# A change to a kernel

A Trainium2 kernel in raw Bass. Each change is traced through the code before it is run; then its result is given, and at the end why.

## The inputs

From the reference program:

~~~python
kernel_name = 'mk_conv_preact_d2_conv_nhwc1024_r4_ba72b6'
~~~

The reference program's inputs, by name, type and shape:

~~~text
x: float32 [8, 16, 16, 256]
L0_conv_w_qkv0: float32 [256, 768]
L0_conv_w_out0: float32 [256, 256]
L0_conv_w_qkv1: float32 [256, 768]
L0_conv_w_out1: float32 [256, 256]
L1_conv_Wq: float32 [256, 256]
L1_conv_bq: float32 [256]
L1_conv_Wk: float32 [256, 256]
L1_conv_bk: float32 [256]
L1_conv_Wv: float32 [256, 256]
L1_conv_bv: float32 [256]
L1_conv_Wo: float32 [256, 256]
L1_conv_bo: float32 [256]
L1_conv_sigma: float32 [1]
~~~

## The kernel

This version passes the check below. Parts that the changes do not touch are left out, as marked.

~~~python
import concourse.bass as bass
from concourse import mybir
from contextlib import ExitStack
FP32 = mybir.dt.float32
FP32R = mybir.dt.float32r
INT32 = mybir.dt.int32
ALU = mybir.AluOpType
ACT = mybir.ActivationFunctionType
AX = mybir.AxisListType
BATCHES, SIDE, DIM = 8, 16, 256
TOKENS = SIDE * SIDE
P = 128
TT = TOKENS // P
CC = DIM // P
HEAD = 16
GROUP = 8
EPS = 1e-5
QUAD = 32
QUADS = P // QUAD
TILES = 2 * TT
PAIR = 32
PAIRS = P // PAIR
FOUR = 2 * PAIR
HALVES = P // FOUR
SEQS = P // SIDE
NEAR = SEQS // HALVES
FAR = 1.0e30
FEW = 2
WIDE = DIM + 2
def tile_of(n):
    return 1 - n // TT, n % TT
def build(nc, x, w_qkv0, w_out0, w_qkv1, w_out1, wq, bq, wk, bk, wv, bv, wo, bo, sigma, out):
    with ExitStack() as ctx:
        def sb(name, shape, dt=FP32):
            return ctx.enter_context(nc.sbuf_tensor(name, shape, dt))
        def sem(name):
            return ctx.enter_context(nc.semaphore(name))
# ... lines 38 to 59 left out
        iota_row = sb("iota_row", [P, 1], INT32)
        iota_j = sb("iota_j", [P, 4, TOKENS], INT32)
        ji = sb("ji", [P, 4, TOKENS])
        part_i = sb("part_i", [P, 4], INT32)
        pi = sb("pi", [P, 4])
        par_i = sb("par_i", [P, 1], INT32)
        head_scale = sb("head_scale", [P, FOUR // HEAD])
        head_i = sb("head_i", [P, 1], INT32)
        head_f = sb("head_f", [P, 1])
        parity = sb("parity", [P, 2])
        ident = sb("ident", [P, P])
        group_avg = sb("group_avg", [P, P])
        block_mask = sb("block_mask", [P, FOUR])
        row_mask = sb("row_mask", [P, P])
        col_mask = sb("col_mask", [P, TT, TOKENS])
        hcol = sb("hcol", [P, TT])
        scratch = sb("scratch", [P, 2, TOKENS])
        gate = sb("gate", [P, 1])
        minus_half = sb("minus_half", [P, CC])
        x_in = sb("x_in", [P, TT, DIM])
        x_res = sb("x_res", [P, TT, DIM])
        moments = [sb(f"moments{k}", [P, CC, 6]) for k in range(2)]
        mv = [sb(f"mv{k}", [P, CC, 2]) for k in range(2)]
        gmean = [sb(f"gmean{k}", [P, CC]) for k in range(2)]
        shift = [sb(f"shift{k}", [P, 2, CC]) for k in range(2)]
# ... lines 85 to 89 left out
        xn_lo = [sb(f"xn_lo{k}", [P, CC, TOKENS], FP32R) for k in range(2)]
        xt_hi = sb("xt_hi", [P, CC, TOKENS], FP32R)
        xt_lo = sb("xt_lo", [P, CC, TOKENS], FP32R)
        k_v = sb("k_v", [P, 2, TT, 2, DIM])
        v_wide = sb("v_wide", [P, 2, TT, NEAR, DIM])
        q = sb("q", [P, 2, CC, TOKENS])
        kv = [sb(f"kv{axis}", [P, HALVES, TT, CC, NEAR, 2, PAIR]) for axis in range(2)]
        o_even = sb("o_even", [P, HALVES, TT * CC, FOUR])
        o_tok = sb("o_tok", [P, 2, TT, DIM])
        o_hi = sb("o_hi", [P, 2, CC, TOKENS], FP32R)
        o_lo = sb("o_lo", [P, 2, CC, TOKENS], FP32R)
        x1 = sb("x1", [P, TT, DIM])
        x1b = sb("x1b", [P, TT, DIM])
        t_hi = sb("t_hi", [P, CC, TOKENS], FP32R)
        t_lo = sb("t_lo", [P, CC, TOKENS], FP32R)
        vp_hi = sb("vp_hi", [P, TT, DIM], FP32R)
# ... lines 106 to 113 left out
        inv_sum = sb("inv_sum", [P, 2, TT])
        row_weights = sb("row_weights", [P, TT, P])
        attn = sb("attn", [P, TT, TOKENS])
        at_hi = sb("at_hi", [P, TT, TT, P], FP32R)
        at_lo = sb("at_lo", [P, TT, TT, P], FP32R)
        y_out = sb("y_out", [P, TT, DIM])
        bank = [ctx.enter_context(nc.psum_tensor(f"bank{i}", [P, 512], FP32)) for i in range(8)]
        trans_bank, stat_bank = bank[0], bank[1]
        kv_bank = bank[2:4]
        qkv_bank = bank[4:6]
        ot_bank = bank[2:4]
        y_bank, t_bank = bank[6], bank[7]
        last_y_bank, last_x_bank, last_t_bank = bank[2], [bank[6], bank[3]], [bank[0], bank[2]]
        last_s_bank, last_at_bank, last_pv_bank = [bank[3], bank[0]], [bank[2], bank[6]], [bank[7], bank[3]]
        o_last = o_even[:, :, :, :].rearrange("p h m a -> p (h m a)").rearrange("p (c n) -> p c n", c=CC)
        t_last, vp_last, at_last, y_last, x1b_last = x_in, x_res, q[:, 0, :, :], q[:, 1, :, :], k_v[:, 0, 0, :, :]
        proj_bank, q_bank = [bank[0], bank[2], bank[4], bank[5]], [bank[7], bank[7]]
        norm_bank = [bank[0], bank[6]]
        first_bank = [bank[0], bank[3]]
        fold_bank, values_fold_bank = bank[7], bank[0]
        xt_first = attn
# ... lines 135 to 139 left out
        iota_done, const_step, consts_ready = sem("iota_done"), sem("const_step"), sem("consts_ready")
# ... lines 141 to 150 left out
        var_ready = [sem(f"var_ready{k}") for k in range(2)]
# ... lines 152 to 157 left out
        kv_proj, kv_taken = sem("kv_proj"), sem("kv_taken")
# ... lines 159 to 162 left out
        kv_masked, kv_masked_act = sem("kv_masked"), sem("kv_masked_act")
        o_even_done, o_done, ot_ready = sem("o_even_done"), sem("o_done"), sem("ot_ready")
# ... lines 165 to 183 left out
        def by_axis(ap, axis):
            return ap.rearrange("p (h w) -> p w h", h=SIDE) if axis == 0 else ap.rearrange("p (h w) -> p h w", h=SIDE)
        LAST = BATCHES - 1
        block = ctx.enter_context(nc.Block())
        @block.sync
        def _(sp):
            def load_x(b):
                sp.dma_start(x_in[:, :, :], x_dram[bass.ds(b, 1), :, :].rearrange("a (t p) d -> p (a t) d", p=P)
                             ).then_inc(x_loaded, 16)
            def load_residual(b):
                sp.dma_start(x_res[:, :, :], x_dram[bass.ds(b, 1), :, :].rearrange("a (t p) d -> p (a t) d", p=P)
                             ).then_inc(res_loaded, 16)
            def store_y(b):
                sp.wait_ge(out_ready, b + 1)
                sp.dma_start(out_dram[bass.ds(b, 1), :, :].rearrange("a (t p) d -> p (a t) d", p=P), y_out[:, :, :]
                             ).then_inc(stored, 16)
# ... lines 200 to 210 left out
            def place_v(b, axis, sequences=range(SEQS)):
                sp.wait_ge(kv_taken, TILES * b + TT * (2 - axis))
                for s in sequences:
                    tokens = slice(s * SIDE, (s + 1) * SIDE)
                    sp.dma_start(v_wide[tokens, axis, :, s % NEAR, :], k_v[tokens, axis, :, 1, :]).then_inc(v_placed[axis], 16)
            def next_x(b):
                sp.wait_ge(xt_ready[0], b)
                load_x(b)
            def next_residual(b):
                sp.wait_ge(x1_ready, b)
                load_residual(b)
            def batch(b, has_prev, next_batches):
                if next_batches >= 2:
                    next_x(b + 2)
                if next_batches >= 1:
                    place_v(b + 1, 1)
                    place_v(b + 1, 0)
                    next_residual(b + 1)
                if has_prev:
                    store_y(b - 1)
            next_x(1)
            sp.wait_ge(v_cleared, 1)
            place_v(0, 1, range(NEAR, SEQS))
            sp.wait_ge(v_cleared, 2)
            place_v(0, 0, range(SEQS - FEW))
            batch(0, False, 2)
            with sp.Fori(1, BATCHES - 2) as b:
                batch(b, True, 2)
            batch(BATCHES - 2, True, 1)
# ... lines 240 to 245 left out
        def _(pool):
            pool.iota(iota_row[:, :], [[0, 1]], base=0, channel_multiplier=1).then_inc(iota_done, 1)
            for i, pattern in ((0, [[1, 256]]), (3, [[1, 32], [0, 8]]), (1, [[1, 16], [0, 16]]), (2, [[0, 16], [1, 16]])):
                pool.iota(iota_j[:, i, :], pattern, base=0, channel_multiplier=0).then_inc(iota_done, 1)
# ... lines 250 to 259 left out
            def inverse_root(k, b):
                pool.wait_ge(var_ready[k], b + 1)
                pool.tensor_tensor(rstd[k][:, :], var_eps[k][:, :], minus_half[:, :], ALU.pow).then_inc(rstd_ready[k], 1)
            pool.memset(minus_half[:, :], -0.5).then_inc(iota_done, 1)
            def clear(axis):
                for t in range(TT):
                    for n in range(0, NEAR, 2):
                        last = pool.memset(v_wide[:, axis, t, n:n + 2, :], 0.0)
                last.then_inc(v_cleared, 1)
# ... lines 269 to 273 left out
            def batch(b, has_prev, has_next):
                if has_next:
                    inverse_root(0, b + 1)
                    turn(b + 1)
                if has_prev:
                    weights(b - 1)
                inverse_root(1, b)
                pool.wait_ge(x1_ready, b + 1)
                pool.wait_ge(out_ready, b)
                if not has_prev:
                    pool.wait_ge(bias_step, 5)
                for t in range(TT):
                    last = pool.tensor_tensor(x1b[:, t, :], x1[:, t, :], bias_out[:, :], ALU.add)
                last.then_inc(x1b_ready, 1)
# ... lines 288 to 306 left out
        def _(act):
# ... lines 308 to 313 left out
            def normalise(k, b):
                act.wait_ge(coef_ready[k], b + 1)
                act.wait_ge(xn_split[k], b - 1 if k == 0 else b)
                if k == 0:
                    act.wait_ge(turned, b)
                for c in range(CC):
                    last = act.activation(xn[k][:, c, :], norm_bank[k][:, c * TOKENS:(c + 1) * TOKENS], ACT.Identity,
                                          bias=nbias[k][:, c:c + 1], scale=rstd[k][:, c:c + 1])
                last.then_inc(xn_ready[k], 1)
            def take_kv(b, i):
                axis, t = tile_of(i)
                src = proj_bank[i]
                act.wait_ge(kv_proj, TILES * b + i + 1)
                act.activation(k_v[:, axis, t, :, :].rearrange("p i d -> p (i d)"), src[:, :], ACT.Copy).then_inc(kv_taken, 1)
            def take_q(b, i, scale=1.0):
                act.wait_ge(q_proj, 2 * b + i + 1)
                act.activation(q[:, 1 - i, :, :].rearrange("p c n -> p (c n)"), q_bank[i][:, :], ACT.Copy, scale=scale).then_inc(q_taken, 1)
            def mask_kv(b, axis):
                act.wait_ge(kv_ready, 2 * b + 2 - axis)
                for head in range(FOUR // HEAD):
                    own = slice(head % 2 * HEAD, (head % 2 + 1) * HEAD)
                    last = act.activation(kv[axis][:, 1, :, :, :, head // 2, own].rearrange("p t c s e -> p (t c s) e"),
                                          kv_bank[1][:, :].rearrange("p (a e) -> p a e", e=PAIR)[:, :, own], ACT.Copy,
                                          scale=head_scale[:, head:head + 1])
                last.then_inc(kv_masked_act, 1)
            def take_even(b, axis):
                act.wait_ge(o_ready, 2 * b + 2 - axis)
                for r in range(HALVES):
                    src = qkv_bank[r][:, :].rearrange("p (m s a) -> p m s a", m=TT * CC, s=2)
                    act.activation(o_even[:, r, :, :], src[:, :, 0, :], ACT.Copy, scale=parity[:, 0:1]).then_inc(o_even_done, 1)
            def split_o(b, axis, banks=ot_bank):
                act.wait_ge(ot_ready, 2 * b + 2 - axis)
                for c in range(CC):
                    last = act.activation(by_axis(o_hi[:, axis, c, :], axis),
                                          banks[1 - axis][:, c * TOKENS:(c + 1) * TOKENS].rearrange("p (s i) -> p s i", s=SIDE), ACT.Copy)
                last.then_inc(o_hi_done, 1)
            def exponentials(b, t):
                act.wait_ge(max_ready, b + 1)
                act.activation(exp_row[:, t, :], log_row[:, t, :], ACT.Exp, bias=neg_max[:, 0, t:t + 1],
                               accum_out=exp_sum[:, 0, t:t + 1])
                act.activation(exp_col[:, t, :], log_col[:, t, :], ACT.Exp, bias=neg_max[:, 1, t:t + 1],
                               accum_out=exp_sum[:, 1, t:t + 1]).then_inc(exp_done, 1)
            def split_attn(b, src=at_bank):
                act.wait_ge(at_ready, b + 1)
                act.activation(at_hi[:, :, :, :].rearrange("p j i q -> p (j i q)"), src[:, :], ACT.Copy).then_inc(at_hi_done, 1)
            def high_t(b):
                act.wait_ge(t_ready, b + 1)
                for c in range(CC):
                    last = act.activation(t_hi[:, c, :], t_bank[:, c * TOKENS:(c + 1) * TOKENS], ACT.Identity, bias=c1[:, c:c + 1])
                last.then_inc(t_hi_done, 1)
            def high_values(b, t):
                act.wait_ge(vp_ready, TT * b + t + 1)
                act.activation(vp_hi[:, t, :], vp_banks[t][:, 0:DIM], ACT.Copy).then_inc(vp_hi_done, 1)
# ... lines 367 to 400 left out
            def high_q(axis):
                act.wait_ge(w_loaded[axis], 32)
                act.activation(wqkv_hi[:, axis, :, 0:DIM], wqkv_in[:, axis, :, 0:DIM], ACT.Copy, scale=DIM ** -0.5)
            def high_kv(axis):
                act.activation(wqkv_hi[:, axis, :, DIM:3 * DIM], wqkv_in[:, axis, :, DIM:3 * DIM], ACT.Copy).then_inc(w_hi_done, 1)
            act.wait_ge(const_step, 1)
            act.activation(head_f[:, :], head_i[:, :], ACT.Copy).then_inc(head_ready, 1)
            def normalise_first():
                act.wait_ge(coef_ready[0], 1)
                act.activation(xn[0][:, 0, :], first_bank[0][:, 0:TOKENS], ACT.Identity,
                               bias=nbias[0][:, 0:1], scale=rstd[0][:, 0:1]).then_inc(xn_ready[0], 1)
            def place_first():
                act.wait_ge(v_cleared, 2)
                act.wait_ge(kv_taken, TT)
                for s in range(NEAR):
                    tokens = slice(s * SIDE, (s + 1) * SIDE)
                    act.dma_start(v_wide[tokens, 1, :, s % NEAR, :], k_v[tokens, 1, :, 1, :]).then_inc(v_placed[1], 16)
            def high_out():
                act.wait_ge(wout_loaded, 32)
                act.activation(wout_hi[:, :, :, :].rearrange("p a c n -> p (a c n)"),
                               wout_in[:, :, :, :].rearrange("p a c n -> p (a c n)"), ACT.Copy).then_inc(w_hi_done, 1)
            def high_fold(dst, step, src=y_bank):
                act.wait_ge(fold_ready, step)
                act.activation(dst[:, :, 0:DIM], src[:, :].rearrange("p (c n) -> p c n", c=CC), ACT.Copy).then_inc(fold_hi_done, 1)
            normalise_first()
            high_q(1)
# ... lines 427 to 474 left out
            for t in range(TT):
                act.wait_ge(vp_ready, TT * LAST + t + 1)
                act.activation(vp_last[:, t, :], vp_banks[t][:, 0:DIM], ACT.Copy).then_inc(last_v_taken, 1)
            for t in range(TT):
                act.wait_ge(last_max, t + 1)
# ... lines 480 to 482 left out
            for t in range(TT):
                act.wait_ge(last_at_ready, t + 1)
                act.activation(at_last[:, t, :], last_at_bank[t][:, 0:TOKENS], ACT.Copy).then_inc(last_at_taken, 1)
        @block.vector
        def _(dve):
            steps = [0]
            def const(inst):
                inst.then_inc(const_step, 1)
                steps[0] += 1
                dve.wait_ge(const_step, steps[0])
            dve.memset(scratch[:, 1, 0:P], 0.0).then_inc(blank_ready, 1)
            dve.wait_ge(iota_done, 1)
            for i, (shift_by, keep) in enumerate(((0, 0x7f), (4, 0x7f), (0, 15), (3, 0x7f))):
                dve.tensor_scalar(part_i[:, i:i + 1], iota_row[:, :], shift_by, keep, ALU.logical_shift_right, ALU.bitwise_and)
            dve.tensor_scalar(head_i[:, :], iota_row[:, :], 4, 3, ALU.logical_shift_right, ALU.bitwise_and)
            const(dve.tensor_scalar(par_i[:, :], iota_row[:, :], 4, 1, ALU.logical_shift_right, ALU.bitwise_and))
            dve.tensor_copy(pi[:, :], part_i[:, :])
            dve.wait_ge(iota_done, 3)
            dve.tensor_copy(ji[:, 0, :], iota_j[:, 0, :])
            const(dve.tensor_copy(ji[:, 3, :], iota_j[:, 3, :]))
            dve.tensor_scalar(ident[:, :], ji[:, 0, 0:P], pi[:, 0:1], None, ALU.is_equal)
            dve.tensor_scalar(group_avg[:, :], ji[:, 3, 0:P], pi[:, 3:4], 1.0 / GROUP, ALU.is_equal, ALU.mult).then_inc(consts_ready, 1)
            def statistics(k, b, banks=None):
                banks = banks or [norm_bank[k]] * CC
                dve.wait_ge(xt_ready[k], b + 1)
# ... lines 508 to 515 left out
            def spread(k, b):
# ... lines 517 to 520 left out
                dve.wait_ge(norm_step[k], 4 * b + 3)
                dve.tensor_tensor(shift[k][:, 1, :], shift[k][:, 0, :], shift[k][:, 0, :], ALU.mult).then_inc(norm_step[k], 1)
                dve.wait_ge(norm_step[k], 4 * b + 4)
                dve.tensor_tensor(shift[k][:, 0, :], shift[k][:, 1, :], mv[k][:, :, 1], ALU.add).then_inc(stat_in[k], 1)
            def variance(k, b):
                dve.wait_ge(stat_sum[k], 2 * b + 2)
                dve.tensor_scalar(var_eps[k][:, :], stat_bank[:, CC:2 * CC], EPS, None, ALU.add).then_inc(var_ready[k], 1)
            def coefficients(k, b):
                dve.wait_ge(rstd_ready[k], b + 1)
                dve.scalar_tensor_tensor(nbias[k][:, :], gmean[k][:, :], -1.0, rstd[k][:, :], ALU.mult, ALU.mult).then_inc(coef_ready[k], 1)
            def split_xn(k, b):
                dve.wait_ge(xn_ready[k], b + 1)
                dve.tensor_copy(xn_hi[k][:, :, :], xn[k][:, :, :]).then_inc(xn_hi_done[k], 1)
                dve.wait_ge(xn_hi_done[k], b if k == 0 else b + 1)
                dve.tensor_tensor(xn_lo[k][:, :, :], xn[k][:, :, :], xn_hi[k][:, :, :].bitcast(FP32), ALU.subtract).then_inc(xn_split[k], 1)
            def mask_kv(b, axis):
                dve.wait_ge(kv_ready, 2 * b + 2 - axis)
                for pair in range(2):
                    last = dve.tensor_tensor(kv[axis][:, 0, :, :, :, pair, :].rearrange("p t c s e -> p (t c s) e"),
                                             kv_bank[0][:, :].rearrange("p (a e) -> p a e", e=PAIR),
                                             block_mask[:, pair * PAIR:(pair + 1) * PAIR].unsqueeze(1).broadcast_to([P, TT * CC * NEAR, PAIR]),
                                             ALU.mult)
                last.then_inc(kv_masked, 1)
            def take_odd(b, axis):
                for r in range(HALVES):
                    dve.wait_ge(o_even_done, 4 * b + 2 * (1 - axis) + r + 1)
                    src = qkv_bank[r][:, :].rearrange("p (m s a) -> p m s a", m=TT * CC, s=2)
                    last = dve.scalar_tensor_tensor(
                        o_tok[:, axis, :, :].rearrange("p t (c h a) -> p (t c) h a", c=CC, h=HALVES)[:, :, r, :],
                        src[:, :, 1, :], parity[:, 1:2], o_even[:, r, :, :], ALU.mult, ALU.add)
                last.then_inc(o_done, 1)
            def split_o(b, axis, banks=ot_bank):
                dve.wait_ge(o_hi_done, 2 * b + 2 - axis)
                for c in range(CC):
                    last = dve.tensor_tensor(by_axis(o_lo[:, axis, c, :], axis),
                                             banks[1 - axis][:, c * TOKENS:(c + 1) * TOKENS].rearrange("p (s i) -> p s i", s=SIDE),
                                             by_axis(o_hi[:, axis, c, :].bitcast(FP32), axis), ALU.subtract)
                last.then_inc(o_lo_done, 1)
            def logits(b, t, s_bank):
                dve.wait_ge(row_done, TT * (b + 1))
                dve.wait_ge(s_ready, TT * (b + 1))
                dve.scalar_tensor_tensor(log_row[:, t, :], s_bank[:, t * TOKENS + t * P:t * TOKENS + (t + 1) * P],
                                         row_term[:, t:t + 1], row_mask[:, :], ALU.add, ALU.add)
                dve.scalar_tensor_tensor(log_col[:, t, :], s_bank[:, t * TOKENS:(t + 1) * TOKENS],
                                         row_term[:, t:t + 1], col_mask[:, t, :], ALU.add, ALU.add).then_inc(logits_done, 1)
            def maxima(b):
                dve.wait_ge(logits_done, TT * (b + 1))
                dve.tensor_reduce(neg_max[:, 0, :], log_row[:, :, :], AX.X, ALU.max, negate=True)
                dve.tensor_reduce(neg_max[:, 1, :], log_col[:, :, :], AX.X, ALU.max, negate=True).then_inc(max_ready, 1)
            def split_attn(b, src=at_bank):
                dve.wait_ge(at_hi_done, b + 1)
                dve.tensor_tensor(at_lo[:, :, :, :].rearrange("p j i q -> p (j i q)"), src[:, :],
                                  at_hi[:, :, :, :].rearrange("p j i q -> p (j i q)").bitcast(FP32), ALU.subtract).then_inc(at_lo_done, 1)
            def final_sum(b, src=pv_bank):
                dve.wait_ge(pv_ready, TT * (b + 1))
                dve.wait_ge(x1b_ready, b + 1)
                dve.wait_ge(stored, 16 * b)
                dve.tensor_tensor(y_out[:, :, :].rearrange("p t d -> p (t d)"), src[:, :],
                                  x1b[:, :, :].rearrange("p t d -> p (t d)"), ALU.add).then_inc(out_ready, 1)
            def invert_sums(b):
                dve.wait_ge(exp_done, TT * (b + 1))
                dve.reciprocal(inv_sum[:, :, :], exp_sum[:, :, :]).then_inc(sums_inverted, 1)
            def low_t(b):
                dve.wait_ge(t_hi_done, b + 1)
                for c in range(CC):
                    last = dve.scalar_tensor_tensor(t_lo[:, c, :], t_bank[:, c * TOKENS:(c + 1) * TOKENS], c1[:, c:c + 1],
                                                    t_hi[:, c, :].bitcast(FP32), ALU.add, ALU.subtract)
                last.then_inc(t_lo_done, 1)
            def low_values(b, t):
                dve.wait_ge(vp_hi_done, TT * b + t + 1)
                dve.tensor_scalar(row_term[:, t:t + 1], vp_banks[t][:, DIM:DIM + 1], s0[:, :], None, ALU.add).then_inc(row_done, 1)
                dve.tensor_tensor(vp_lo[:, t, :], vp_banks[t][:, 0:DIM], vp_hi[:, t, :].bitcast(FP32), ALU.subtract
                                  ).then_inc(vp_lo_done, 1)
# ... lines 594 to 646 left out
            def low_qkv(axis):
                dve.wait_ge(w_hi_done, 2 - axis)
                dve.scalar_tensor_tensor(wqkv_lo[:, axis, :, 0:DIM], wqkv_in[:, axis, :, 0:DIM], DIM ** -0.5,
                                         wqkv_hi[:, axis, :, 0:DIM].bitcast(FP32), ALU.mult, ALU.subtract)
                dve.tensor_tensor(wqkv_lo[:, axis, :, DIM:3 * DIM], wqkv_in[:, axis, :, DIM:3 * DIM],
                                  wqkv_hi[:, axis, :, DIM:3 * DIM].bitcast(FP32), ALU.subtract).then_inc(w_split, 1)
            def low_out():
                dve.wait_ge(w_hi_done, 3)
                dve.tensor_tensor(wout_lo[:, :, :, :].rearrange("p a c n -> p (a c n)"), wout_in[:, :, :, :].rearrange("p a c n -> p (a c n)"),
                                  wout_hi[:, :, :, :].rearrange("p a c n -> p (a c n)").bitcast(FP32), ALU.subtract).then_inc(w_split, 1)
            def low_fold(lo, hi, step, src=y_bank):
                dve.wait_ge(fold_hi_done, step)
                dve.tensor_tensor(lo[:, :, 0:DIM], src[:, :].rearrange("p (c n) -> p c n", c=CC),
                                  hi[:, :, 0:DIM].bitcast(FP32), ALU.subtract).then_inc(fold_split, 1)
            def take_wo():
                dve.wait_ge(wot_ready, 1)
                dve.tensor_copy(wo_t[:, :, :].rearrange("p c n -> p (c n)"), y_bank[:, :]).then_inc(wot_done, 1)
            def take_columns():
                dve.wait_ge(fold_ready, 2)
                const(dve.tensor_copy(r_col[:, :], fold_bank[:, DIM:DIM + CC]))
                dve.tensor_copy(c1[:, :], fold_bank[:, DIM + CC:DIM + 2 * CC]).then_inc(bias_step, 1)
                dve.tensor_copy(s0[:, :], fold_bank[:, DIM + 2 * CC:DIM + 2 * CC + 1]).then_inc(bias_step, 1)
                dve.tensor_tensor(bias_out[:, :], fold_bank[:, 0:DIM], bo_row[:, :], ALU.add).then_inc(bias_step, 1)
            def low_values_weights():
                dve.tensor_copy(wvo_hi[:, :, DIM:WIDE], r_col[:, :].unsqueeze(2).broadcast_to([P, CC, WIDE - DIM])).then_inc(r_split, 1)
                low_fold(wvo_lo, wvo_hi, 2, values_fold_bank)
                dve.wait_ge(r_split, 1)
                dve.tensor_tensor(wvo_lo[:, :, DIM:WIDE], r_col[:, :].unsqueeze(2).broadcast_to([P, CC, WIDE - DIM]),
                                  wvo_hi[:, :, DIM:WIDE].bitcast(FP32), ALU.subtract).then_inc(r_split, 1)
            def make_mask(i):
                mask, width, along, mine, across, same = masks[i]
                outside, dist = scratch[:, 0, 0:width], scratch[:, 1, 0:width]
                const(dve.tensor_scalar(dist, ji[:, along, 0:width], mine, None, ALU.subtract))
                dve.tensor_tensor(dist, dist, dist, ALU.mult)
                const(dve.tensor_scalar(outside, ji[:, across, 0:width], same, -FAR, ALU.not_equal, ALU.mult))
                const(dve.scalar_tensor_tensor(mask, dist, neg_gw[:, :], outside, ALU.mult, ALU.add))
            statistics(0, 0, first_bank)
            spread(0, 0)
            dve.wait_ge(iota_done, 5)
            const(dve.tensor_copy(ji[:, 1:3, :], iota_j[:, 1:3, :]))
            variance(0, 0)
            dve.wait_ge(head_ready, 1)
            dve.tensor_scalar(head_scale[:, :], ji[:, 0, 0:FOUR // HEAD], head_f[:, :], None, ALU.is_equal)
            dve.tensor_scalar(block_mask[:, :], ji[:, 1, 0:FOUR], head_f[:, :], None, ALU.is_equal)
            const(dve.tensor_copy(parity[:, 1:2], par_i[:, :]))
            dve.tensor_scalar(parity[:, 0:1], parity[:, 1:2], -1.0, 1.0, ALU.mult, ALU.add).then_inc(consts_ready, 1)
            coefficients(0, 0)
            dve.wait_ge(coef_ready[0], 1)
            dve.tensor_scalar(xn[0][:, 1, :], first_bank[1][:, TOKENS:2 * TOKENS], rstd[0][:, 1:2], nbias[0][:, 1:2],
                              ALU.mult, ALU.add).then_inc(first_half_ready, 1)
            dve.wait_ge(first_half_ready, 1)
            dve.wait_ge(xn_ready[0], 1)
# ... lines 699 to 808 left out
        def _(pe):
            def product(dst, pairs, first=True, final=True):
                passes = [(a, b) for (a_hi, a_lo), (b_hi, b_lo) in pairs
                          for a, b in ((a_hi, b_hi), (a_hi, b_lo), (a_lo, b_hi))]
                for i, (a, b) in enumerate(passes):
                    last = pe.matmul(dst, a, b, start=(first and i == 0), stop=(final and i == len(passes) - 1))
                return last
            def transpose_tokens(src, dst):
                for c in range(CC):
                    for t in range(TT):
                        last = pe.transpose(dst[:, c * TOKENS + t * P:c * TOKENS + (t + 1) * P],
                                            src[:, t, c * P:(c + 1) * P], ident[:, :])
                return last
            def group_mean(k, b):
                pe.wait_ge(stat_in[k], 2 * b + 1)
                pe.matmul(stat_bank[:, 0:CC], group_avg[:, :], mv[k][:, :, 0], start=True, stop=True).then_inc(stat_sum[k], 1)
            def tiled_average(first, src):
                for quad in range(QUADS):
                    rows, cols = slice(quad // 2 * FOUR, (quad // 2 + 1) * FOUR), slice(quad * QUAD, (quad + 1) * QUAD)
                    last = pe.matmul(stat_bank[cols, first:first + CC], group_avg[rows, cols], src[rows], start=True, stop=True)
                return last
            def tiled_mean(b):
                pe.wait_ge(stat_in[0], 2 * b + 1)
                carry()
                tiled_average(0, mv[0][:, :, 0]).then_inc(stat_sum[0], 1)
            def tiled_variance(b):
                pe.wait_ge(stat_in[0], 2 * b + 2)
                carry()
                tiled_average(CC, shift[0][:, 0, :]).then_inc(stat_sum[0], 1)
            def group_variance(k, b):
                pe.wait_ge(stat_in[k], 2 * b + 2)
                pe.matmul(stat_bank[:, CC:2 * CC], group_avg[:, :], shift[k][:, 0, :], start=True, stop=True).then_inc(stat_sum[k], 1)
            def keep_busy(count, source=ident, dst=bank[5]):
                for i in range(count):
                    pe.matmul(dst[:, (i % 4) * P:(i % 4 + 1) * P], source[:, 0:P], source[:, 0:P], start=True, stop=True)
# ... lines 844 to 854 left out
            def project_q(b, i):
                axis = 1 - i
                hi, lo = (xt_hi, xt_lo) if axis == 0 else (xn_hi[0], xn_lo[0])
                for m in range(CC):
                    last = product(q_bank[i][:, m * TOKENS:(m + 1) * TOKENS],
                                   [((wqkv_hi[:, axis, c, m * P:(m + 1) * P], wqkv_lo[:, axis, c, m * P:(m + 1) * P]),
                                     (hi[:, c, :], lo[:, c, :])) for c in range(CC)])
                last.then_inc(q_proj, 1)
            def carry():
                pe.sem_inc(pe_waited, 1)
            def key_value(b, axis):
                pe.wait_ge(kv_taken, TILES * b + TT * (2 - axis))
                pe.wait_ge(v_placed[axis], 16 * SEQS * (b + 1))
                carry()
                for t in range(TT):
                    for c in range(CC):
                        for r in range(HALVES):
                            rows = slice(FOUR * r, FOUR * (r + 1))
                            first = (t * CC + c) * P
                            for pair in range(PAIRS):
                                channels = slice(c * P + pair * PAIR, c * P + (pair + 1) * PAIR)
                                last = pe.matmul(kv_bank[r][pair * PAIR:(pair + 1) * PAIR, first:first + P],
                                                 k_v[rows, axis, t, 0, channels], v_wide[rows, axis, t, :, channels], start=True, stop=True)
                last.then_inc(kv_ready, 1)
            def queries(b, axis):
                pe.wait_ge(kv_masked, 2 * b + 2 - axis)
                pe.wait_ge(kv_masked_act, 2 * b + 2 - axis)
                pe.wait_ge(q_taken, 2 * b + 2 - axis)
                if axis == 1:
                    pe.wait_ge(kv_taken, TILES * (b + 1))
                else:
                    pe.wait_ge(o_done, 2 * b + 1)
                carry()
                for t in range(TT):
                    for c in range(CC):
                        for r in range(HALVES):
                            rows = slice(FOUR * r, FOUR * (r + 1))
                            to = (t * CC + c) * 2 * FOUR
                            for quad in range(QUADS):
                                first = t * P + quad * QUAD
                                pair = 2 * (quad % 2)
                                last = pe.matmul(qkv_bank[r][quad * QUAD:(quad + 1) * QUAD, to:to + 2 * FOUR],
                                                 q[rows, axis, c, first:first + QUAD],
                                                 kv[axis][rows, quad // 2, t, c, pair:pair + 2, :, :], start=True, stop=True)
                last.then_inc(o_ready, 1)
            def transpose_output(b, axis, banks=ot_bank):
                pe.wait_ge(o_done, 2 * b + 2 - axis)
                for c in range(CC):
                    for t in range(TT):
                        last = pe.transpose(banks[1 - axis][:, c * TOKENS + t * P:c * TOKENS + (t + 1) * P],
                                            o_tok[:, axis, t, c * P:(c + 1) * P], ident[:, :])
                last.then_inc(ot_ready, 1)
            def project_out(b, axis, dst=y_bank):
                pe.wait_ge(o_lo_done, 2 * b + 2 - axis)
                for t in range(TT):
                    last = product(dst[:, t * DIM:(t + 1) * DIM],
                                   [((o_hi[:, axis, c, t * P:(t + 1) * P], o_lo[:, axis, c, t * P:(t + 1) * P]),
                                     (wout_hi[:, axis, c, :], wout_lo[:, axis, c, :])) for c in range(CC)],
                                   first=(axis == 1 and t == 0), final=(axis == 0 and t == TT - 1))
                if axis == 0:
                    last.then_inc(y_ready, 1)
            def project_t(b):
                pe.wait_ge(xn_split[1], b + 1)
                for m in range(CC):
                    last = product(t_bank[:, m * TOKENS:(m + 1) * TOKENS],
                                   [((g_hi[:, c, m * P:(m + 1) * P], g_lo[:, c, m * P:(m + 1) * P]),
                                     (xn_hi[1][:, c, :], xn_lo[1][:, c, :])) for c in range(CC)])
                last.then_inc(t_ready, 1)
            def project_values(b, t):
                if t == 1:
                    pe.wait_ge(t_lo_done, b + 1)
                product(vp_banks[t][:, 0:WIDE],
                        [((xn_hi[1][:, c, t * P:(t + 1) * P], xn_lo[1][:, c, t * P:(t + 1) * P]),
                          (wvo_hi[:, c, :], wvo_lo[:, c, :])) for c in range(CC)]).then_inc(vp_ready, 1)
            def scores(b, t, s_bank):
                pe.wait_ge(t_lo_done, b + 1)
                product(s_bank[:, t * TOKENS:(t + 1) * TOKENS],
                        [((t_hi[:, c, t * P:(t + 1) * P], t_lo[:, c, t * P:(t + 1) * P]),
                          (xn_hi[1][:, c, :], xn_lo[1][:, c, :])) for c in range(CC)]).then_inc(s_ready, 1)
# ... lines 934 to 941 left out
            def weighted_values(b, i, dst=pv_bank):
                pe.wait_ge(at_lo_done, b + 1)
                product(dst[:, i * DIM:(i + 1) * DIM],
                        [((at_hi[:, j, i, :], at_lo[:, j, i, :]), (vp_hi[:, j, :], vp_lo[:, j, :])) for j in range(TT)]
                        ).then_inc(pv_ready, 1)
            def transpose_wo():
                pe.wait_ge(l1_loaded, 2 * 16)
                pe.wait_ge(fold_split, 1)
                for e in range(CC):
                    for o in range(CC):
                        last = pe.transpose(y_bank[:, e * DIM + o * P:e * DIM + (o + 1) * P], wl1[:, 3, o, e * P:(e + 1) * P], ident[:, :])
                last.then_inc(wot_ready, 1)
            def fold_columns(i, weight, vector):
                for m in range(CC):
                    for e in range(CC):
                        pe.matmul(fold_bank[:, DIM + 2 * i + m:DIM + 2 * i + m + 1], wl1[:, weight, e, m * P:(m + 1) * P],
                                  bias_in[:, vector, e:e + 1], start=(e == 0), stop=(e == CC - 1))
            def fold_scalar():
                for e in range(CC):
                    pe.matmul(fold_bank[:, DIM + 2 * CC:DIM + 2 * CC + 1], bq_rep[:, e, :], bias_in[:, 1, e:e + 1],
                              start=(e == 0), stop=(e == CC - 1))
            def fold_row():
                pe.wait_ge(wot_done, 1)
                for e in range(CC):
                    last = pe.matmul(fold_bank[:, 0:DIM], bv2_rep[:, e, :], wo_t[:, e, :], start=(e == 0), stop=(e == CC - 1))
                last.then_inc(fold_ready, 1)
            def fold_values(m):
                pe.wait_ge(kv_taken, TILES + 1)
                for e in range(CC):
                    last = pe.matmul(values_fold_bank[:, m * DIM:(m + 1) * DIM], wl1[:, 2, e, m * P:(m + 1) * P], wo_t[:, e, :],
                                     start=(e == 0), stop=(e == CC - 1))
                if m == CC - 1:
                    last.then_inc(fold_ready, 1)
            def transpose_x(b):
                pe.wait_ge(x_loaded, 16 * (b + 1))
                transpose_tokens(x_in, norm_bank[0]).then_inc(xt_ready[0], 1)
# ... lines 978 to 1051 left out
            def plain(dst, pairs):
                for n, (a, b) in enumerate(pairs):
                    last = pe.matmul(dst, a, b, start=(n == 0), stop=(n == len(pairs) - 1))
                return last
# ... lines 1056 to 1063 left out
            def fold_g(m, e):
                return pe.matmul(y_bank[:, m * DIM:(m + 1) * DIM], wl1[:, 0, e, m * P:(m + 1) * P], wl1[:, 1, e, :],
                                 start=(e == 0), stop=(e == CC - 1))
# ... lines 1067 to 1078 left out
            def first_q(i):
                axis = 1 - i
                x_first = xt_first if axis == 0 else xn[0]
                for m in range(CC):
                    last = plain(q_bank[i][:, m * TOKENS:(m + 1) * TOKENS],
                                 [(wqkv_in[:, axis, c, m * P:(m + 1) * P], x_first[:, c, :]) for c in range(CC)])
                last.then_inc(q_proj, 1)
# ... lines 1086 to 1140 left out
            scores(LAST - 1, 0, bank[0])
            scores(LAST - 1, 1, bank[0])
            pe.wait_ge(o_done, 2 * BATCHES)
            for c in range(CC):
                for t in range(TT):
                    last = pe.transpose((bank[3], bank[7])[c][:, c * TOKENS + t * P:c * TOKENS + (t + 1) * P],
                                        o_tok[:, 0, t, c * P:(c + 1) * P], ident[:, :])
            last.then_inc(ot_ready, 1)
            project_out(LAST, 1, last_y_bank)
            pe.wait_ge(last_o_taken, 2)
            for t in range(TT):
                for c in range(CC):
                    last = pe.matmul(last_y_bank[:, t * DIM:(t + 1) * DIM], o_last[:, c, t * P:(t + 1) * P], wout_in[:, 0, c, :],
# ... lines 1154 to 1156 left out
            for t, done in ((0, x1_half), (1, x1_ready)):
                pe.wait_ge(done, 1 if t == 0 else BATCHES)
                for c in range(CC):
                    last = pe.transpose(last_x_bank[c][:, c * TOKENS + t * P:c * TOKENS + (t + 1) * P], x1[:, t, c * P:(c + 1) * P], ident[:, :])
# ... lines 1161 to 1177 left out
            def last_values(t):
                product(vp_banks[t][:, 0:WIDE],
                        [((xn_hi[1][:, c, t * P:(t + 1) * P], xn_lo[1][:, c, t * P:(t + 1) * P]),
                          (wvo_hi[:, c, :], wvo_lo[:, c, :])) for c in range(CC)]).then_inc(vp_ready, 1)
            def last_scores(t):
                pe.wait_ge(last_t_taken, 2)
                for c in range(CC):
                    last = pe.matmul(last_s_bank[t][:, 0:TOKENS], t_last[:, c, t * P:(t + 1) * P], xn[1][:, c, :],
                                     start=(c == 0), stop=(c == CC - 1))
                last.then_inc(s_ready, 1)
# ... lines 1188 to 1206 left out
_INS = ['x', 'L0_conv_w_qkv0', 'L0_conv_w_out0', 'L0_conv_w_qkv1', 'L0_conv_w_out1', 'L1_conv_Wq', 'L1_conv_bq',
        'L1_conv_Wk', 'L1_conv_bk', 'L1_conv_Wv', 'L1_conv_bv', 'L1_conv_Wo', 'L1_conv_bo', 'L1_conv_sigma']
_OUTS = [((8, 16, 16, 256), 'float32')]
def kernel(**inputs):
# ... lines 1211 to 1216 left out
    for name in _INS:
        a = _np.ascontiguousarray(inputs[name])
        arrays[f"in_{name}_dram"] = a
        args.append(nc.dram_tensor(f"in_{name}_dram", a.shape, _mybir.dt.from_np(a.dtype), kind="ExternalInput").ap())
    for i, (shape, dtype) in enumerate(_OUTS):
        dt = _mybir.dt.from_np(_np.dtype(dtype))
        args.append(nc.dram_tensor(f"out_{i}_dram", shape, dt, kind="ExternalOutput").ap())
# ... lines 1224 to 1227 left out
~~~

## The check

Each version is built for the chip and then run in the instruction-level simulator with its race detector on. The run must end, and the outputs must be finite and agree with the reference within bounds. A version can fail by a data race, a semaphore race, a deadlock, NaN or inf, wrong values, a read of memory that it has not written, or a refusal by the build. The simulator fills memory that was never written with NaN and refuses most reads of bytes that still belong to an earlier tile.

## Change 1, to the kernel above

~~~diff
--- before.py
+++ after.py
@@ -23,7 +23,10 @@
 FOUR = 2 * PAIR
 HALVES = P // FOUR
 SEQS = P // SIDE
-NEAR = SEQS // HALVES
+NEAR = QUAD // SIDE
+FIRST = 4
+BLOCKS = TT * CC
+SPAN = NEAR * PAIR
 FAR = 1.0e30
 FEW = 2
 WIDE = DIM + 2
@@ -63,13 +66,13 @@
         part_i = sb("part_i", [P, 4], INT32)
         pi = sb("pi", [P, 4])
         par_i = sb("par_i", [P, 1], INT32)
-        head_scale = sb("head_scale", [P, FOUR // HEAD])
+        head_scale = sb("head_scale", [P, PAIR // HEAD])
         head_i = sb("head_i", [P, 1], INT32)
         head_f = sb("head_f", [P, 1])
         parity = sb("parity", [P, 2])
         ident = sb("ident", [P, P])
         group_avg = sb("group_avg", [P, P])
-        block_mask = sb("block_mask", [P, FOUR])
+        block_mask = sb("block_mask", [P, SPAN])
         row_mask = sb("row_mask", [P, P])
         col_mask = sb("col_mask", [P, TT, TOKENS])
         hcol = sb("hcol", [P, TT])
@@ -93,9 +96,9 @@
         k_v = sb("k_v", [P, 2, TT, 2, DIM])
         v_wide = sb("v_wide", [P, 2, TT, NEAR, DIM])
         q = sb("q", [P, 2, CC, TOKENS])
-        kv = [sb(f"kv{axis}", [P, HALVES, TT, CC, NEAR, 2, PAIR]) for axis in range(2)]
-        o_even = sb("o_even", [P, HALVES, TT * CC, FOUR])
-        o_tok = sb("o_tok", [P, 2, TT, DIM])
+        kv = [sb(f"kv{axis}", [P, QUADS * BLOCKS, SPAN]) for axis in range(2)]
+        o_even = sb("o_even", [P, PAIRS * BLOCKS, PAIR])
+        o_tok = sb("o_tok", [P, 2, PAIRS, BLOCKS, PAIR])
         o_hi = sb("o_hi", [P, 2, CC, TOKENS], FP32R)
         o_lo = sb("o_lo", [P, 2, CC, TOKENS], FP32R)
         x1 = sb("x1", [P, TT, DIM])
@@ -117,15 +120,18 @@
         at_hi = sb("at_hi", [P, TT, TT, P], FP32R)
         at_lo = sb("at_lo", [P, TT, TT, P], FP32R)
         y_out = sb("y_out", [P, TT, DIM])
-        bank = [ctx.enter_context(nc.psum_tensor(f"bank{i}", [P, 512], FP32)) for i in range(8)]
+        near_banks = [ctx.enter_context(nc.psum_tensor(f"bank{i}", [P, 512], FP32)) for i in range(2)]
+        tiled = ctx.enter_context(nc.psum_tensor("tiled", [P, PAIRS, 512], FP32))
+        far_banks = [ctx.enter_context(nc.psum_tensor(f"bank{i}", [P, 512], FP32)) for i in (6, 7)]
+        bank = near_banks + [tiled[:, g, :] for g in range(PAIRS)] + far_banks
         trans_bank, stat_bank = bank[0], bank[1]
-        kv_bank = bank[2:4]
-        qkv_bank = bank[4:6]
-        ot_bank = bank[2:4]
+        tiled_parts = tiled[:, :, :].rearrange("p g (m i a) -> p (g m) i a", m=BLOCKS, i=2)
+        kv_part, o_part = tiled_parts[:, :, 0, :], tiled_parts[:, :, 1, :]
+        ot_bank = [bank[1], bank[3]]
         y_bank, t_bank = bank[6], bank[7]
         last_y_bank, last_x_bank, last_t_bank = bank[2], [bank[6], bank[3]], [bank[0], bank[2]]
         last_s_bank, last_at_bank, last_pv_bank = [bank[3], bank[0]], [bank[2], bank[6]], [bank[7], bank[3]]
-        o_last = o_even[:, :, :, :].rearrange("p h m a -> p (h m a)").rearrange("p (c n) -> p c n", c=CC)
+        o_last = o_even[:, :, :].rearrange("p m a -> p (m a)").rearrange("p (c n) -> p c n", c=CC)
         t_last, vp_last, at_last, y_last, x1b_last = x_in, x_res, q[:, 0, :, :], q[:, 1, :, :], k_v[:, 0, 0, :, :]
         proj_bank, q_bank = [bank[0], bank[2], bank[4], bank[5]], [bank[7], bank[7]]
         norm_bank = [bank[0], bank[6]]
@@ -230,7 +236,7 @@
                     store_y(b - 1)
             next_x(1)
             sp.wait_ge(v_cleared, 1)
-            place_v(0, 1, range(NEAR, SEQS))
+            place_v(0, 1, range(FIRST, SEQS))
             sp.wait_ge(v_cleared, 2)
             place_v(0, 0, range(SEQS - FEW))
             batch(0, False, 2)
@@ -330,17 +336,15 @@
                 act.activation(q[:, 1 - i, :, :].rearrange("p c n -> p (c n)"), q_bank[i][:, :], ACT.Copy, scale=scale).then_inc(q_taken, 1)
             def mask_kv(b, axis):
                 act.wait_ge(kv_ready, 2 * b + 2 - axis)
-                for head in range(FOUR // HEAD):
-                    own = slice(head % 2 * HEAD, (head % 2 + 1) * HEAD)
-                    last = act.activation(kv[axis][:, 1, :, :, :, head // 2, own].rearrange("p t c s e -> p (t c s) e"),
-                                          kv_bank[1][:, :].rearrange("p (a e) -> p a e", e=PAIR)[:, :, own], ACT.Copy,
-                                          scale=head_scale[:, head:head + 1])
+                for head in range(PAIR // HEAD):
+                    own = slice(head * HEAD, (head + 1) * HEAD)
+                    last = act.activation(kv[axis][:, 2 * BLOCKS:, :].rearrange("p m (s e) -> p m s e", s=NEAR)[:, :, :, own],
+                                          kv_part[:, 2 * BLOCKS:, :].rearrange("p m (s e) -> p m s e", s=NEAR)[:, :, :, own],
+                                          ACT.Copy, scale=head_scale[:, head:head + 1])
                 last.then_inc(kv_masked_act, 1)
             def take_even(b, axis):
                 act.wait_ge(o_ready, 2 * b + 2 - axis)
-                for r in range(HALVES):
-                    src = qkv_bank[r][:, :].rearrange("p (m s a) -> p m s a", m=TT * CC, s=2)
-                    act.activation(o_even[:, r, :, :], src[:, :, 0, :], ACT.Copy, scale=parity[:, 0:1]).then_inc(o_even_done, 1)
+                act.activation(o_even[:, :, :], o_part[:, :, 0:PAIR], ACT.Copy, scale=parity[:, 0:1]).then_inc(o_even_done, 1)
             def split_o(b, axis, banks=ot_bank):
                 act.wait_ge(ot_ready, 2 * b + 2 - axis)
                 for c in range(CC):
@@ -412,7 +416,7 @@
             def place_first():
                 act.wait_ge(v_cleared, 2)
                 act.wait_ge(kv_taken, TT)
-                for s in range(NEAR):
+                for s in range(FIRST):
                     tokens = slice(s * SIDE, (s + 1) * SIDE)
                     act.dma_start(v_wide[tokens, 1, :, s % NEAR, :], k_v[tokens, 1, :, 1, :]).then_inc(v_placed[1], 16)
             def high_out():
@@ -494,7 +498,7 @@
             dve.wait_ge(iota_done, 1)
             for i, (shift_by, keep) in enumerate(((0, 0x7f), (4, 0x7f), (0, 15), (3, 0x7f))):
                 dve.tensor_scalar(part_i[:, i:i + 1], iota_row[:, :], shift_by, keep, ALU.logical_shift_right, ALU.bitwise_and)
-            dve.tensor_scalar(head_i[:, :], iota_row[:, :], 4, 3, ALU.logical_shift_right, ALU.bitwise_and)
+            dve.tensor_scalar(head_i[:, :], iota_row[:, :], 4, 1, ALU.logical_shift_right, ALU.bitwise_and)
             const(dve.tensor_scalar(par_i[:, :], iota_row[:, :], 4, 1, ALU.logical_shift_right, ALU.bitwise_and))
             dve.tensor_copy(pi[:, :], part_i[:, :])
             dve.wait_ge(iota_done, 3)
@@ -535,20 +539,13 @@
                 dve.tensor_tensor(xn_lo[k][:, :, :], xn[k][:, :, :], xn_hi[k][:, :, :].bitcast(FP32), ALU.subtract).then_inc(xn_split[k], 1)
             def mask_kv(b, axis):
                 dve.wait_ge(kv_ready, 2 * b + 2 - axis)
-                for pair in range(2):
-                    last = dve.tensor_tensor(kv[axis][:, 0, :, :, :, pair, :].rearrange("p t c s e -> p (t c s) e"),
-                                             kv_bank[0][:, :].rearrange("p (a e) -> p a e", e=PAIR),
-                                             block_mask[:, pair * PAIR:(pair + 1) * PAIR].unsqueeze(1).broadcast_to([P, TT * CC * NEAR, PAIR]),
-                                             ALU.mult)
-                last.then_inc(kv_masked, 1)
+                dve.tensor_tensor(kv[axis][:, 0:2 * BLOCKS, :], kv_part[:, 0:2 * BLOCKS, :],
+                                  block_mask[:, :].unsqueeze(1).broadcast_to([P, 2 * BLOCKS, SPAN]), ALU.mult
+                                  ).then_inc(kv_masked, 1)
             def take_odd(b, axis):
-                for r in range(HALVES):
-                    dve.wait_ge(o_even_done, 4 * b + 2 * (1 - axis) + r + 1)
-                    src = qkv_bank[r][:, :].rearrange("p (m s a) -> p m s a", m=TT * CC, s=2)
-                    last = dve.scalar_tensor_tensor(
-                        o_tok[:, axis, :, :].rearrange("p t (c h a) -> p (t c) h a", c=CC, h=HALVES)[:, :, r, :],
-                        src[:, :, 1, :], parity[:, 1:2], o_even[:, r, :, :], ALU.mult, ALU.add)
-                last.then_inc(o_done, 1)
+                dve.wait_ge(o_even_done, 2 * b + 2 - axis)
+                dve.scalar_tensor_tensor(o_tok[:, axis, :, :, :].rearrange("p g m a -> p (g m) a"), o_part[:, :, PAIR:SPAN],
+                                         parity[:, 1:2], o_even[:, :, :], ALU.mult, ALU.add).then_inc(o_done, 1)
             def split_o(b, axis, banks=ot_bank):
                 dve.wait_ge(o_hi_done, 2 * b + 2 - axis)
                 for c in range(CC):
@@ -686,8 +683,9 @@
             const(dve.tensor_copy(ji[:, 1:3, :], iota_j[:, 1:3, :]))
             variance(0, 0)
             dve.wait_ge(head_ready, 1)
-            dve.tensor_scalar(head_scale[:, :], ji[:, 0, 0:FOUR // HEAD], head_f[:, :], None, ALU.is_equal)
-            dve.tensor_scalar(block_mask[:, :], ji[:, 1, 0:FOUR], head_f[:, :], None, ALU.is_equal)
+            dve.tensor_scalar(head_scale[:, :], ji[:, 0, 0:PAIR // HEAD], head_f[:, :], None, ALU.is_equal)
+            for s in range(NEAR):
+                dve.tensor_scalar(block_mask[:, s * PAIR:(s + 1) * PAIR], ji[:, 1, 0:PAIR], head_f[:, :], None, ALU.is_equal)
             const(dve.tensor_copy(parity[:, 1:2], par_i[:, :]))
             dve.tensor_scalar(parity[:, 0:1], parity[:, 1:2], -1.0, 1.0, ALU.mult, ALU.add).then_inc(consts_ready, 1)
             coefficients(0, 0)
@@ -863,46 +861,45 @@
             def carry():
                 pe.sem_inc(pe_waited, 1)
             def key_value(b, axis):
-                pe.wait_ge(kv_taken, TILES * b + TT * (2 - axis))
+                pe.wait_ge(kv_taken, TILES * (b + 1))
+                if axis == 0:
+                    pe.wait_ge(o_done, 2 * b + 1)
                 pe.wait_ge(v_placed[axis], 16 * SEQS * (b + 1))
                 carry()
                 for t in range(TT):
                     for c in range(CC):
-                        for r in range(HALVES):
-                            rows = slice(FOUR * r, FOUR * (r + 1))
-                            first = (t * CC + c) * P
+                        m = t * CC + c
+                        for g in range(QUADS):
+                            rows = slice(g * QUAD, (g + 1) * QUAD)
                             for pair in range(PAIRS):
                                 channels = slice(c * P + pair * PAIR, c * P + (pair + 1) * PAIR)
-                                last = pe.matmul(kv_bank[r][pair * PAIR:(pair + 1) * PAIR, first:first + P],
+                                last = pe.matmul(kv_part[pair * PAIR:(pair + 1) * PAIR, g * BLOCKS + m, :],
                                                  k_v[rows, axis, t, 0, channels], v_wide[rows, axis, t, :, channels], start=True, stop=True)
                 last.then_inc(kv_ready, 1)
             def queries(b, axis):
                 pe.wait_ge(kv_masked, 2 * b + 2 - axis)
                 pe.wait_ge(kv_masked_act, 2 * b + 2 - axis)
                 pe.wait_ge(q_taken, 2 * b + 2 - axis)
-                if axis == 1:
-                    pe.wait_ge(kv_taken, TILES * (b + 1))
-                else:
-                    pe.wait_ge(o_done, 2 * b + 1)
                 carry()
                 for t in range(TT):
                     for c in range(CC):
-                        for r in range(HALVES):
-                            rows = slice(FOUR * r, FOUR * (r + 1))
-                            to = (t * CC + c) * 2 * FOUR
+                        m = t * CC + c
+                        for g in range(PAIRS):
+                            rows = slice(g * PAIR, (g + 1) * PAIR)
                             for quad in range(QUADS):
                                 first = t * P + quad * QUAD
-                                pair = 2 * (quad % 2)
-                                last = pe.matmul(qkv_bank[r][quad * QUAD:(quad + 1) * QUAD, to:to + 2 * FOUR],
+                                last = pe.matmul(o_part[quad * QUAD:(quad + 1) * QUAD, g * BLOCKS + m, :],
                                                  q[rows, axis, c, first:first + QUAD],
-                                                 kv[axis][rows, quad // 2, t, c, pair:pair + 2, :, :], start=True, stop=True)
+                                                 kv[axis][rows, quad * BLOCKS + m, :], start=True, stop=True)
                 last.then_inc(o_ready, 1)
             def transpose_output(b, axis, banks=ot_bank):
                 pe.wait_ge(o_done, 2 * b + 2 - axis)
+                if axis == 1 and banks is ot_bank:
+                    pe.wait_ge(var_ready[0], b + 2)
                 for c in range(CC):
                     for t in range(TT):
                         last = pe.transpose(banks[1 - axis][:, c * TOKENS + t * P:c * TOKENS + (t + 1) * P],
-                                            o_tok[:, axis, t, c * P:(c + 1) * P], ident[:, :])
+                                            o_tok[:, axis, :, t * CC + c, :], ident[:, :])
                 last.then_inc(ot_ready, 1)
             def project_out(b, axis, dst=y_bank):
                 pe.wait_ge(o_lo_done, 2 * b + 2 - axis)
@@ -1144,7 +1141,7 @@
             for c in range(CC):
                 for t in range(TT):
                     last = pe.transpose((bank[3], bank[7])[c][:, c * TOKENS + t * P:c * TOKENS + (t + 1) * P],
-                                        o_tok[:, 0, t, c * P:(c + 1) * P], ident[:, :])
+                                        o_tok[:, 0, :, t * CC + c, :], ident[:, :])
             last.then_inc(ot_ready, 1)
             project_out(LAST, 1, last_y_bank)
             pe.wait_ge(last_o_taken, 2)
~~~

### Trace

1. The hunks in order.
   - Constants: NEAR 4→2, plus FIRST=4, BLOCKS=4, SPAN=64.
   - Buffers: head_scale [P,2], block_mask [P,64], kv [P,16,64], o_even [P,16,32], o_tok [P,2,4,4,32]. v_wide shrinks through NEAR.
   - PSUM: banks 2 to 5 become one tensor `tiled`, with views kv_part and o_part. ot_bank becomes banks 1 and 3. o_last is re-viewed.
   - SP and ACT: placement ranges use FIRST.
   - ACT: mask_kv takes two heads, take_even is one instruction with one increment.
   - DVE: head_i keeps one bit; mask_kv and take_odd are one instruction each; block_mask is built in two pieces.
   - PE: key_value and queries use 32-row tiles, with waits moved. transpose_output gains a var_ready[0] wait. Two transposes read the new o_tok.

2. PSUM geometry. `tiled` is [P,4,512]. The split (m i a) with m=4, i=2 gives a=64. Block g*4+m starts at column m*128 of bank 2+g: kv_part has columns m*128 to +63, o_part the next 64. Block 0 is bank 2, columns 0-63; block 6 is bank 3, columns 256-319; block 15 is bank 5, columns 384-447, with o to 511. The g step of 512 equals 4*128, so (g m) merges. Each 64-column output stays in one bank. Total is 2+4+2 banks, which is all eight.

3. Placement of values. `v_wide[tokens, axis, :, s % NEAR, :]` puts sequence 0 in slot 0, 5 in slot 1 and 7 in slot 1. Quad g holds sequences 2g and 2g+1, so each 32-row product sees two slots with zeros elsewhere. clear runs n=0 only, covering slots 0:2 for each t. For axis 1, ACT places 0..3 and SP places 4..7, eight increments of 16. FIRST equals the old NEAR, so `16 * SEQS * (b + 1)` still closes.

4. Values of key_value. The stationary operand is [32,32], the moving one [32,2,32], N=64, output kv_part[pair rows, g*4+m]. With g=0,m=0 it reaches bank 2; with g=3,m=3 it reaches bank 5. Does any bank receive two row tiles? No: row tile g alone writes bank 2+g. The Trainium skill's tiling and PSUM pages forbid different row tiles in one bank at once and allow different column tiles. In queries, rows g again write only bank 2+g. Every matmul has start=True and stop=True, so cleared bits in a bank lose no partial sum.

5. Masks. head_i = (p>>4)&1. ji[:,1,0:32] is 0 for 16 columns, then 1, because the iota is [[1,16],[0,16]]. Both halves of block_mask get it, so channel p of a pair keeps only its own head. head_scale column 0 or 1 compares with the same bit. DVE masks blocks 0:8 (banks 2,3) while ACT masks 8:16 (banks 4,5), disjoint banks. ACT's operands are [P,8,2,16], three free dimensions; DVE's mask is in SBUF, so it has one PSUM input.

6. Output choice. For a token in partition p, slot (p>>4)&1 is its sequence. take_even scales o_part[..., 0:32] by 1-parity; take_odd adds o_part[..., 32:64] times parity. For p=20 the slot is 1, which is right. queries reads kv block quad*4+m, matching the write index g*4+m. o_tok[:, axis, :, t*CC+c, :] walks g then a, giving channel g*32+a of half c, 128 columns. Is a two-dimensional free pattern legal there? Partitions come from dim 0 and later dims are element steps; the code already feeds PE such operands in v_wide. The page set gives no contrary shape rule for transpose.

7. Counts. o_even_done now rises once per axis: waits 1 and 2 for b=0, 7 and 8 for b=3, 15 and 16 for b=7. The matching wait `2 * b + 2 - axis` agrees. kv_masked, kv_masked_act and o_done still rise once per axis.

8. Readers of banks 2 to 5. key_value(b,1) overwrites projection banks 2, 4 and 5; `kv_taken, TILES * (b + 1)` covers all four takes. queries(b,1) writes o_part after both masks. key_value(b,0) waits `o_done, 2 * b + 1`, after take_odd, which itself follows take_even, so no engine still reads. queries(b,0) comes behind both masks of axis 0. o_even is rewritten only after o_ready, hence after that o_done.

9. Can the moved waits deadlock? key_value(b,0) needs queries(b,1) issued earlier. The old key_value had no mask wait yet reused banks 2,3 for both axes, so the old PE order needed queries(b,1), with its kv_masked wait, in front. key_value(b,1) needs all four projections issued before it; DVE needs take_odd(b,1) before mask_kv(b,0). Those orders lie in attention and project, left out, so nothing printed settles them.

10. Bank 1 as ot for axis 1. It shares stat_bank, columns 0 to 3. Before overwriting, PE waits var_ready[0] ≥ b+2 (2 for b=0, 8 for b=6), so variance(0,b+1) has read it. Its mean read precedes: variance waits stat_sum 2b+2, which follows stat_in raised by the shift chain. The next statistics, group_mean(1,b), depend on x1, and thus on project_out behind `o_lo_done`, so split_o has finished with bank 1. For b=7 the wait would be 9 while var_ready[0] ends at 8. The guard `banks is ot_bank` skips it if the last call names other banks. That call is left out; the axis-0 transpose there is already inline with its own banks, so a banks parameter has use mainly for axis 1. Pool's batch order, inverse_root(0,b+1) before inverse_root(1,b), is consistent with early statistics.

11. Bank 3 for axis 0 waits `o_done` 2b+2, after the last read of tiled banks, and project_out waits o_lo_done before later PE work.

12. keep_busy writes bank 5 by default. A call between key_value and queries would now touch kv_part; its calls are left out, as are at_bank, pv_bank and vp_banks. bank[2..5] are now 2-D views [P,512], and the printed uses only slice them.

13. Weighing. Indices, masks, counts and bank sharing agree. The riskiest new access is the axis-1 transpose into bank 1 over the statistics, closed by `pe.wait_ge(var_ready[0], b + 2)` before it and o_lo_done after it. What remains is a deadlock if an unprinted order differs, or a conflict from an unprinted bank user. The forecast is a pass.

Verdict before the run: it passes the check (chance of passing: 75 in 100).

### Result

The version was refused by the build.

~~~text
AssertionError: matmul: the stationary operand (lhsT) lowers to [[1024, 128], [128, 4], [1, 32]], which must be a [K, M] pattern with exactly one free dimension (got 3 dims including the partition dim); slice or rearrange lhsT so its free dims merge (the compiler back end: "RHS AP can only have one free dimension")
  line 1221, in kernel: build(nc, *args)
  line 806, in build: @block.tensor
  line 1113, in _: transpose_output(0, 1)
  line 901, in transpose_output: last = pe.transpose(banks[1 - axis][:, c * TOKENS + t * P:c * TOKENS + (t + 1) * P],
~~~

## Trying a fix

The refusal is about the source of `pe.transpose` in `transpose_output(0, 1)`, which is its stationary operand. `o_tok` is declared `[P, 2, PAIRS, BLOCKS, PAIR]`, so one partition holds 1024 elements, and `o_tok[:, axis, :, t * CC + c, :]` steps 4 pairs by 128 and 32 channels by 1. A merge needs a pair step of 32. The new declaration, which puts blocks inside pairs, set this off; the inline axis-0 transpose has the same slip. A repair can make the 128 channels of one (t, c) contiguous. Loosening the PE access cannot do that, so in this patch `take_odd` places them. The former `[P, 2, TT, DIM]` layout has channel c*128 + g*32 + a, exactly the wanted order. Writing each pair group separately keeps each operand to two free dimensions.

~~~diff
--- before.py
+++ after.py
@@ -99,5 +99,5 @@
         kv = [sb(f"kv{axis}", [P, QUADS * BLOCKS, SPAN]) for axis in range(2)]
         o_even = sb("o_even", [P, PAIRS * BLOCKS, PAIR])
-        o_tok = sb("o_tok", [P, 2, PAIRS, BLOCKS, PAIR])
+        o_tok = sb("o_tok", [P, 2, TT, DIM])
         o_hi = sb("o_hi", [P, 2, CC, TOKENS], FP32R)
         o_lo = sb("o_lo", [P, 2, CC, TOKENS], FP32R)
@@ -545,6 +545,10 @@
             def take_odd(b, axis):
                 dve.wait_ge(o_even_done, 2 * b + 2 - axis)
-                dve.scalar_tensor_tensor(o_tok[:, axis, :, :, :].rearrange("p g m a -> p (g m) a"), o_part[:, :, PAIR:SPAN],
-                                         parity[:, 1:2], o_even[:, :, :], ALU.mult, ALU.add).then_inc(o_done, 1)
+                for g in range(PAIRS):
+                    blocks = slice(g * BLOCKS, (g + 1) * BLOCKS)
+                    last = dve.scalar_tensor_tensor(
+                        o_tok[:, axis, :, :].rearrange("p t (c g a) -> p (t c) g a", c=CC, g=PAIRS)[:, :, g, :],
+                        o_part[:, blocks, PAIR:SPAN], parity[:, 1:2], o_even[:, blocks, :], ALU.mult, ALU.add)
+                last.then_inc(o_done, 1)
             def split_o(b, axis, banks=ot_bank):
                 dve.wait_ge(o_hi_done, 2 * b + 2 - axis)
@@ -900,5 +904,5 @@
                     for t in range(TT):
                         last = pe.transpose(banks[1 - axis][:, c * TOKENS + t * P:c * TOKENS + (t + 1) * P],
-                                            o_tok[:, axis, :, t * CC + c, :], ident[:, :])
+                                            o_tok[:, axis, t, c * P:(c + 1) * P], ident[:, :])
                 last.then_inc(ot_ready, 1)
             def project_out(b, axis, dst=y_bank):
@@ -1142,5 +1146,5 @@
                 for t in range(TT):
                     last = pe.transpose((bank[3], bank[7])[c][:, c * TOKENS + t * P:c * TOKENS + (t + 1) * P],
-                                        o_tok[:, 0, :, t * CC + c, :], ident[:, :])
+                                        o_tok[:, 0, t, c * P:(c + 1) * P], ident[:, :])
             last.then_inc(ot_ready, 1)
             project_out(LAST, 1, last_y_bank)
~~~

Each transpose now reads 128 adjacent elements, one free dimension. The four writes per axis cover all 512 elements once, and `o_done` still rises once, on the last. The size of `o_tok` stays 1024 elements per partition. The new writes are disjoint and use the operand form of the original loop. The remaining risk is what the build refusal hid: left-out orders around the `var_ready[0]` wait, or left-out users of banks 2 to 5. Chance of passing: 76 in 100.

The patched version passed the check.

The run confirms the cause for the check; the patched version was not run on a chip. The patch cures the fault: both transposes read one contiguous run. It gives up the single-instruction `take_odd`, now four writes per axis, and the new `o_tok` shape. Declaring `o_tok` as `[P, 2, BLOCKS, PAIRS, PAIR]`, with the writer and the slices indexed to match, would give the same order in memory, so it is another spelling of this patch. The inline axis-0 edit was not tested alone, so it is not proven separately.

## Why change 1 failed

The deciding rule comes from the build's message: the stationary operand of a matmul, and so the source of a PE transpose, must lower to a pattern with exactly one free dimension. Before the change, `o_tok[:, axis, t, c * P:(c + 1) * P]` took one run of adjacent channels, and `take_odd` did the reordering as it wrote. That protected both transposes.

On a chip. The build refuses this version, so no program exists and nothing reaches a chip.

The trace in hindsight. Step 6 went wrong. It found the right operand and asked the right question, then closed it with "the code already feeds PE such operands in v_wide". There `v_wide` is the moving operand of `key_value`. The stationary one is `k_v[rows, axis, t, 0, channels]`, a single run of 32. The step assumed without checking that both operand positions accept the same patterns, and took the lack of a contrary rule as leave.

The printed stationary operands show the contrast: `wqkv_hi[:, axis, c, m * P:(m + 1) * P]`, `q[rows, axis, c, first:first + QUAD]`, `at_hi[:, j, i, :]` and the old `o_tok` slice each have one contiguous free run. Writing out the steps of the new source would have marked it, with its inline twin, as the odd one among the stationary patterns in the printed code.

Step 13 then ranked ordering risks highest and left the operand shape out of the remaining doubts. The patched version passed with the moved waits as they were, so those doubts did not decide the case.

To carry over. When a buffer read by a PE transpose or as a matmul's stationary operand is laid out anew, write out the slice's steps and counts and check that its free dims merge into one. A multi-dimensional moving operand elsewhere is no evidence for the stationary side.
